# A change to a kernel

A Trainium2 kernel in Tile. Each change is traced through the code before it is run; then its result is given, and at the end why.

## The inputs

From the reference program:

~~~python
kernel_name = 'mk_conv_seq_d2_conv_nchw1024_94f0dd'
~~~

The reference program's inputs, by name, type and shape:

~~~text
x: float32 [4, 1024, 32, 32]
L0_conv_w_qkv: float32 [3072, 1024]
L0_conv_b_qkv: float32 [3072]
L0_conv_q_norm_w: float32 [1024]
L0_conv_k_norm_w: float32 [1024]
L0_conv_w_proj: float32 [1024, 1024]
L0_conv_norm_out_w: float32 [1024]
L1_conv_w1: float32 [256, 1024, 1, 1]
L1_conv_b1: float32 [256]
L1_conv_g1: float32 [256]
L1_conv_be1: float32 [256]
L1_conv_w2: float32 [256, 256, 3, 3]
L1_conv_b2: float32 [256]
L1_conv_g2: float32 [256]
L1_conv_be2: float32 [256]
L1_conv_w3: float32 [1024, 256, 1, 1]
L1_conv_b3: float32 [1024]
L1_conv_g3: float32 [1024]
L1_conv_be3: float32 [1024]
L1_conv_residual_scale: float32 [1]
~~~

## The kernel

This version passes the check below. Parts that the changes do not touch are left out, as marked.

~~~python
from collections import deque
from contextlib import ExitStack
import numpy as np
import concourse.bass as bass
import concourse.tile as tile
from concourse import mybir
from concourse.masks import make_identity
from concourse._compat import with_exitstack
F32 = mybir.dt.float32
AF = mybir.ActivationFunctionType
ALU = mybir.AluOpType
AX = mybir.AxisListType
PSUM = bass.MemoryType.PSUM
DRAM = bass.MemoryType.DRAM
P = 128
B, C, H, W = 4, 1024, 32, 32
N = H * W
NT = C // P
HD = 64
NHP = C // (2 * HD)
CH = 512
NCH = N // CH
# ... lines 23 to 41 left out
NH = NT // 2
# ... lines 43 to 47 left out
QT = CH // 2
# ... lines 49 to 59 left out
def program(ctx, tc, x, wblk, w2, w3, vecs, cos, sin, out, bad):
# ... lines 61 to 64 left out
    dram = ctx.enter_context(tc.tile_pool(name=f"dram{u}", bufs=1, space=DRAM))
    x1d = dram.tile([NT, P, B * N], F32, name=f"x1d{u}")
    h1d = dram.tile([NPT, P, B * N], F32, name=f"h1d{u}")
# ... lines 68 to 105 left out
    h2stats = const.tile([P, NPT, B * NCH, nc.vector.BN_STATS_DIM], F32, name="h2stats")
    h1stats = const.tile([P, NPT, B * NCH, nc.vector.BN_STATS_DIM], F32, name="h1stats")
    wd = dram.tile([4 * NG, len(SUMS), P, NH * P], F32, name=f"wd{u}")
    wd2 = dram.tile([4, len(OUTER), len(SUMS), P, CH], F32, name=f"wd2{u}")
    dens = dram.tile([P, CH], F32, name=f"dens{u}")
    inv_d = dram.tile([3 * B, N], F32, name=f"inv_d{u}")
    norms_done = list(range(3 * B))
    with tc.tile_pool(name=f"st{u}", bufs=2) as st, ExitStack() as s:
        tp = s.enter_context(tc.tile_pool(name=f"tp{u}", bufs=1))
# ... lines 115 to 118 left out
        acc = s.enter_context(tc.tile_pool(name=f"acc{u}", bufs=2))
# ... lines 120 to 122 left out
        cosT = tp.tile([P, N], F32, tag="cos", name="cosT")
        sinT = tp.tile([P, N], F32, tag="sin", name="sinT")
# ... lines 125 to 133 left out
        half = [slice(c * CH, (c + 1) * CH) for c in range(NCH)]
        psum = {}
        open_pools = ExitStack()
        def psum_for(stage):
            open_pools.close()
            psum.clear()
            sizes = {
                "proj": [("o1", [P, CH], 4), ("o2", [P, CH], 4)],
                "att": [("sc", [P, 2, CH], 3), ("cx", [P, 2, CH], 1)],
            }[stage]
            for name, shape, bufs in sizes:
                pool = open_pools.enter_context(
                    tc.tile_pool(name=f"{name}{u}{nc.next_id()}", bufs=bufs, space=PSUM, reuse_waits="tile")
# ... lines 147 to 151 left out
        def temp(name):
            return tmp.tile([P, CH], F32, tag="tmp", name=name)
# ... lines 154 to 158 left out
        def chunk(name):
            return wring.tile([P, NH, P], F32, tag="w", name=name)
        def flat(t):
            return t.rearrange("p a b -> p (a b)")
        def block(base, f, ih, name):
            t = chunk(f"w_{name}")
            nc.sync.dma_start(flat(t), wblk[base + f][:, ih * NH * P : (ih + 1) * NH * P])
# ... lines 166 to 180 left out
        later, waiting = [], deque()
# ... lines 182 to 184 left out
        def after(n, step):
            later.append((pace["at"] + n, step))
# ... lines 187 to 202 left out
        def sums(ts, bs, i):
            at, low = slice(i, i + 2), slice(i + NH, i + NH + 2)
# ... lines 205 to 210 left out
        def queue_sums(ts, bs):
            for i in range(0, NH, 2):
                waiting.append((7 * TT, lambda i=i: sums(ts, bs, i)))
        def project(b, base, bs, ts, outs, bias, squares, tag, w1=None):
            right = {
                "A11": lambda i: bs[:, i, half[0]], "A12": lambda i: bs[:, i + NH, half[0]],
                "S2": lambda i: ts[1][:, i, :], "S1": lambda i: ts[0][:, i, :],
                "S3": lambda i: bs[:, i, half[1]], "S4": lambda i: bs[:, i + NH, half[1]],
                "A22": lambda i: ts[2][:, i, :],
            }
            def product(o, w, name, first, last):
                r = right[name]
                for i in range(NH):
                    nc.tensor.matmul(
                        o, w[:, i, :], r(i), start=first and i == 0, stop=last and i == NH - 1,
# ... lines 226 to 282 left out
        def quarters(of, ob, tb, oq, tq, tokens=False):
            if tokens:
                return of[:, 4 * tb + 2 * tq : 4 * tb + 2 * tq + 2, ob * CH + oq * QT : ob * CH + (oq + 1) * QT]
            return of[:, 4 * ob + 2 * oq : 4 * ob + 2 * oq + 2, tb * CH + tq * QT : tb * CH + (tq + 1) * QT]
        def quarter(t, base, k, oq, iq, queue=nc.sync):
# ... lines 288 to 291 left out
            else:
                at = base + ob * NG + 2 * oq
                src = wblk[at : at + 2][:, :, ih * CH + iq * QT : ih * CH + (iq + 1) * QT]
# ... lines 295 to 307 left out
        def prepare_blocks(base, g, alloc, queue):
            a11, a12, a21, a22 = a = alloc(f"blk_{base}_{g}")
            for i, t in enumerate(a):
                ih = i % 2
                queue.dma_start(t, wblk[base + g + NG * (i // 2)][:, ih * NH * P : (ih + 1) * NH * P])
# ... lines 313 to 350 left out
        def project2(b, which, base, right, room, spare, first, dest, tokens, tag, ready):
# ... lines 352 to 393 left out
            def whole(c, h):
                ob, tb = (int(i) - 1 for i in c)
                if tokens:
                    return dest[:, 4 * tb + 2 * h : 4 * tb + 2 * h + 2, ob * CH : (ob + 1) * CH]
# ... lines 398 to 402 left out
            def outer_done(k):
# ... lines 404 to 407 left out
                if k in finished:
                    ready(finished[k])
# ... lines 410 to 466 left out
        def qk_proj(b, base, bs, ts, bias, dst, tag, w1=None, two=None, bias_later=False):
# ... lines 468 to 486 left out
            def ready(c):
# ... lines 488 to 496 left out
            project2(b, two[0], base, *two[1:], dst, False, tag, ready)
# ... lines 498 to 514 left out
                if k < 2:
                    e[3 - k] = quarters(dest, 0, 1, 1, 1 - k, tokens)
                    return e[0], e[1], e[2], e[3]
                return e[0], e[1], right(k, 0, 1), e[2 + k % 2]
            def spare(k, oq, tq):
                return right(1, k % 2, 1) if (oq, tq) == (0, 1) else right(1, oq, 0)
            return right, room, spare
        def beside(bs, ts, units, odd):
            def room(k):
                at = 8 + 4 * ((k + odd) % 2)
                return units[at : at + 4]
            def spare(k, oq, tq):
                return units[2 * (k % 2)] if (oq, tq) == (0, 1) else units[4 + 2 * oq]
            return operand(bs, ts), room, spare
        def inverse_rms(total, eps, scale, name, then):
            r = temp(f"rms_{name}")[:, :QT]
            row = inv_d[norms_done.pop(0)]
            def root():
                o = bank("o2" if name in ("q_0", "k_0") else "o1", f"ss_{name}")[:, :QT]
                for q in range(4):
                    nc.tensor.matmul(
                        o[q * QH : (q + 1) * QH, :], ones[:, :QH], total[:, q * QT : (q + 1) * QT],
                        start=True, stop=True,
                    )
                nc.scalar.activation(r, o, AF.Sqrt, bias=eps, scale=scale)
                after(0.5, invert)
            def invert():
                spend(3 * TT)
                nc.vector.reciprocal(r, r)
                nc.gpsimd.dma_start(row.rearrange("(q t) -> q t", q=4), r[::QH, :])
                nc.gpsimd.dma_start(total, row.partition_broadcast(P))
                after(2.5, then)
            after(4, root)
        def rope(b, dst, total, eps, scale, w, tag, biased=True):
            def tables():
                for t in (sinT, cosT):
                    nc.vector.tensor_tensor(t, t, total, ALU.mult)
            def turn(f):
                k, other = dst[:, f, :], big_temp(f"{tag}s_{b}_{f}")
                for i, (t, table) in enumerate(((other, sinT), (k, cosT))):
                    if w is not None:
                        nc.vector.scalar_tensor_tensor(t, k, w[i][:, f : f + 1], table, ALU.mult, ALU.mult)
                    elif biased:
                        nc.vector.tensor_tensor(t, k, table, ALU.mult)
                    else:
                        nc.vector.scalar_tensor_tensor(t, k, col("bq", f), table, ALU.add, ALU.mult)
                for i in range(2):
                    nc.gpsimd.dma_start(dst[i::2, f, :], other[1 - i :: 2, :], accum_op=ALU.add)
                if f == NT - 1 and (b, tag) != (B - 1, "k"):
                    load_tables(nc.gpsimd)
                    pace["tables"] = pace["at"] + 3.7
            def then():
                if pace["at"] < pace["tables"]:
                    after(pace["tables"] - pace["at"], then)
                    return
                waiting.append((4 * TT, tables))
                for f in range(NT):
                    waiting.append((4 * TT, lambda f=f: turn(f)))
            inverse_rms(total, eps, scale, f"{tag}_{b}", then)
        def shifts(q_all, k_all, n, hp, c):
            rows = []
            for j in range(2):
                d = slice(j * HD, (j + 1) * HD)
                row = temp(f"row_{n}_{j}")[0:1, :]
                for t in range(CH // P):
                    sc = bank("sc", f"sm_{n}_{j}_{t}")
                    q = q_all[d, hp, c * CH + t * P : c * CH + (t + 1) * P]
                    for kh in range(N // CH):
                        nc.tensor.matmul(sc[:, kh], q, k_all[d, hp, half[kh]], start=True, stop=True)
                    m = acc.tile([P, 1], F32, tag="m", name=f"m_{n}_{j}_{t}")
                    nc.vector.tensor_reduce(m, sc.rearrange("p a k -> p (a k)"), AX.X, ALU.max, negate=True)
                    o = bank("sc", f"mt_{n}_{j}_{t}")[:, 0]
                    nc.tensor.matmul(o[0:1, :P], m, ident, start=True, stop=True)
                    nc.vector.tensor_copy(row[:, t * P : (t + 1) * P], o[0:1, :P])
                rows.append(row)
            return rows
        def mean_of_v(q_all, c, hp, w, engine=nc.gpsimd):
            cx = q_all[:, hp, half[c]]
            nc.vector.tensor_tensor(cx, cx, w, ALU.mult)
            engine.tensor_scalar(cx, cx, col("bv", hp), None, ALU.add)
# ... lines 595 to 601 stand in the diff
                for t in range(N // P):
                    p = probs_[:, t]
                    sc = bank("sc", f"sc_{n}_{t}")
                    for keys in (low, high):
                        for j, d in enumerate((low, high)):
                            nc.tensor.matmul(
                                sc[keys, j], k_all[d, hp, t * P + keys.start : t * P + keys.stop], q_all[d, hp, at],
                                start=True, stop=bad is not None,
                            )
                    if bad is None:
                        for j in range(2):
                            nc.tensor.matmul(sc[:, j], ones[0:1, :], rows[j], start=False, stop=True)
                    nc.scalar.activation(p, sc, AF.Exp)
                    if t == 1:
                        if late:
                            late.pop(0)()
                        if fold and hp % 2 == 0:
                            d_ = fold[hp // 4][:, hp % 4 // 2 * 2 : hp % 4 // 2 * 2 + 2, :]
                        else:
                            d_ = acc.tile([P, 2, CH], F32, tag="tot", name=f"den_{n}")
                    if t == 3:
                        load_parts()
                    if t == 1:
                        nc.vector.tensor_tensor(d_, probs[0], p, ALU.add)
                    elif t > 1:
                        nc.vector.tensor_tensor(d_, d_, p, ALU.add)
                    probs.append(p)
                if (c, hp) == (NCH - 1, NHP - 1):
                    then()
                o = bank("cx", f"cx_{n}")
                for t in range(N // P):
                    for j in range(2):
                        h0 = (2 * hp + j) * HD
                        for i, keys in enumerate((low, high)):
                            nc.tensor.matmul(
                                o[j * HD : (j + 1) * HD, i], v[keys, t, h0 : h0 + HD], probs[t][keys, j],
                                start=(t == 0), stop=(t == N // P - 1),
                            )
                cx = q_all[:, hp, at]
                nc.scalar.copy(cx, o[:, 0])
                if b == 0 and (c, hp) != (NCH - 1, NHP - 1):
                    other = temp(f"cx_{n}")
                    nc.scalar.copy(other, o[:, 1])
# ... lines 645 to 659 stand in the diff
                    slow.pop(0)()
                if waiting:
                    next_waiting()
                slots = NCH * NHP - 1
                if extra and steps_in_all == 0 and hp > 0:
                    extra.pop(0)()
                for _ in range(len(extra) - -(-steps_in_all * max(slots - 1 - c * NHP - hp, 0) // slots) if steps_in_all else 0):
                    extra.pop(0)()
                if contexts:
                    nc.vector.tensor_tensor(contexts[0][0], *contexts.pop(0), ALU.add)
                if eights and eights[0][0] <= c * NHP + hp:
                    eights.pop(0)[1]()
                if hp % 2 == 0 or fold:
                    continue
                if (c, hp) == (NCH - 1, NHP - 1):
                    last_inverses(b, c, hp, n, sums_of_four(n, sums_), ready)
                else:
                    late.append(lambda n=n, hp=hp, ds=sums_: inverses(b, c, hp, n, sums_of_four(n, ds), ready))
                sums_ = []
        def sums_of_four(n, sums_):
            if n == f"0_{NCH - 1}_{NHP - 1}":
                bank("sc", f"skip_{n}")
            dn = bank("sc", f"dn_{n}")[:, 0]
            for i, d_ in enumerate(sums_):
                for j in range(2):
                    q = slice((2 * i + j) * QH, (2 * i + j + 1) * QH)
                    nc.tensor.matmul(dn[q, :], ones[:, :QH], d_[:, j], start=True, stop=True)
            return dn
        half_done, eights = [], []
        low, high = slice(0, P // 2), slice(P // 2, P)
        def halve(hp, d_, home):
            if hp % 2 == 0:
                nc.gpsimd.dma_start(home[low], home[high], accum_op=ALU.add)
# ... lines 693 to 713 stand in the diff
            few = st.tile([P, 8 * CH // P], F32, tag="few", name=f"few_{n}")[:, :per]
            rows = dens[k : k + rows_, :].rearrange("r (a t) -> (r a) t", t=per)
            nc.sync.dma_start(few, rows)
            return few, rows
        def inverses(b, c, hp, n, dn, ready):
            r = temp(f"rec_{n}")
            k = 2 * ((b * NCH + c) * NHP + hp - 1)
            nc.scalar.copy(r, dn)
            few, rows = to_few(n, k, 4, r[::QH, :])
            def invert():
                nc.vector.reciprocal(few, few)
                nc.sync.dma_start(rows, few)
                spread(c, hp, n, ready, [dens[k + j : k + j + 3 : 2, :] for j in range(2)])
            half_done.append((0, invert))
        def last_inverses(b, c, hp, n, dn, ready):
            k = 2 * ((b * NCH + c) * NHP + hp - 1)
            r = temp(f"rec_{n}")
            nc.scalar.copy(r, dn)
            nc.vector.reciprocal(r, r)
            nc.gpsimd.dma_start(dens[k : k + 4, :], r[::QH, :])
            spread(c, hp, n, ready, [dens[k + j : k + j + 3 : 2, :] for j in range(2)], nc.gpsimd)
        def spread(c, hp, n, ready, rows, queue=nc.sync):
            w = big_temp(f"inv_{n}")
            for j in range(2):
                queue.dma_start(
                    w[j * HD : (j + 1) * HD, :].rearrange("p (i t) -> p i t", i=2), rows[j].partition_broadcast(HD)
                )
            for i in range(2):
                ready.append((c, hp - 1 + i, w[:, half[i]]))
        def o_norm(b, total, ys):
            def norm(f):
                y = ys[:, f, :]
                nc.vector.scalar_tensor_tensor(y, y, col("ow", f), total, ALU.mult, ALU.mult)
                nc.gpsimd.dma_start(x1d[f, :, b * N : (b + 1) * N], y)
            def then():
                waiting.extend([(2 * TT, lambda f=f: norm(f)) for f in range(NT)])
            inverse_rms(total, eps_rms, 1.0 / C, f"y_{b}", then)
        def last_norm(b, total, ys):
            def norm(f):
                y = ys[:, f, :]
                nc.vector.scalar_tensor_tensor(y, y, col("ow", f), total, ALU.mult, ALU.mult)
                nc.gpsimd.dma_start(y, x[b, f * P : (f + 1) * P, :], accum_op=ALU.add)
                if f == NT - 1:
                    for i in range(NT):
                        nc.gpsimd.dma_start(x1d[i, :, b * N : (b + 1) * N], ys[:, i, :])
            def then():
                waiting.extend([(2 * TT, lambda f=f: norm(f)) for f in range(NT)])
            inverse_rms(total, eps_rms, 1.0 / C, f"y_{b}", then)
        def conv1_weights(name):
            return [[block(W1, f, ih, f"c1_{name}_{f}_{ih}") for ih in range(2)] for f in range(NPT)]
        def conv1(b, f, c, w, ys, then=None):
            o = bank("o2", f"c1_{b}_{c}_{f}")
            for i in range(NT):
                ih, ii = divmod(i, NH)
                nc.tensor.matmul(
                    o, w[f][ih][:, ii, :], ys[:, i, half[c]], start=(i == 0), stop=(i == NT - 1)
                )
                if i == NH - 1:
                    product_done()
            h = temp(f"h1_{b}_{c}_{f}")
            nc.scalar.activation(h, o, AF.Identity, bias=col("b1", f))
            def done():
                keep_h1(b, f, c, h)
                if then is not None:
                    then()
            after(1, done)
            product_done()
        def keep_h1(b, f, c, h):
            nc.vector.bn_stats(h1stats[:, f, b * NCH + c, :], h)
            nc.sync.dma_start(h1d[f, :, b * N + c * CH : b * N + (c + 1) * CH], h)
        def conv1_sums(w):
            (a11, a12), (a21, a22) = w
            s2, s1, s3, s4 = (chunk(f"c1_{o}") for o in SUMS)
            nc.vector.tensor_tensor(s1, a21, a22, ALU.add)
            nc.vector.tensor_tensor(s2, s1, a11, ALU.subtract)
            nc.vector.tensor_tensor(s3, a11, a21, ALU.subtract)
            nc.vector.tensor_tensor(s4, a12, s2, ALU.subtract)
            return s2, s1, s3, s4
        def t_sums(ys, t1, t2, i, steps=range(4)):
            at, low = slice(i, i + 2), slice(i + NH, i + NH + 2)
# ... lines 794 to 797 left out
        def four(o, wt, rows, first, last):
            for i in range(NH):
                nc.tensor.matmul(
                    o, wt[:, i, :], rows(i), start=first and i == 0, stop=last and i == NH - 1,
                    skip_group_check=True,
                )
        def conv1_first(b, ys, w):
# ... lines 805 to 810 left out
            four(o2, w[0][1], lambda i: ys[:, i + NH, half[0]], True, True)
# ... lines 812 to 816 left out
        def conv1_rest(b, ys, w, ss, t1, t2):
# ... lines 818 to 838 left out
            four(o2, ss[3], lambda i: ys[:, i + NH, half[1]], False, True)
# ... lines 840 to 845 left out
            four(o, w[1][1], lambda i: ys[:, i + NH, half[0]], False, True)
# ... lines 847 to 862 left out
        def filters():
# ... lines 864 to 872 left out
            steps.append(load)
            two = [tp.tile([P, 2, CH], F32, tag=n, name=f"u2_{n}") for n in ("cos", "sin")]
# ... lines 875 to 879 left out
            for dy in range(3):
                r = raw[dy]
                steps.append(lambda r=r: sums_of(r[:, 0], r[:, 1], r[:, 3], r[:, 2]))
            for h in range(2):
                js = slice(2 * h, 2 * h + 2)
                steps.append(lambda h=h, js=js: sums_of(*(raw[dy][:, js] for dy in range(3)), two[h]))
# ... lines 886 to 894 left out
        def t_tiles(b):
            return [tp.tile([P, NH, CH], F32, tag=f"T{i}", name=f"t{i}_{b}") for i in range(3)]
# ... lines 897 to 904 left out
        def pieces_of(tile, cols=NCH):
# ... lines 906 to 914 left out
            ]
            for which, base in enumerate((WQ, WV, WP, WK))
        }
        def blocks_of(base):
            return [lambda alloc, queue, g=g: prepare_blocks(base, g, alloc, queue) for g in range(NG)]
        vector_and_act = {mybir.EngineType.DVE, mybir.EngineType.Activation}
        regions = ExitStack()
        regions.enter_context(tc.manual_schedule(engines=vector_and_act))
        psum_for("proj")
        xs = {0: x_tile(0)}
        ts = {0: t_tiles(0)}
        w1 = [chunk("w_q_0_0_0")]
        for i in range(NH):
            if i < 2:
                part = slice(0, 1) if i == 0 else slice(1, NH)
                src = wblk[WQ][:, : NH * P].rearrange("p (a b) -> p a b", a=NH)
                nc.sync.dma_start(w1[0][:, part, :], src[:, part, :])
            load_x(0, 0, (i,))
        warm = bank("o2", "warm")
        for _ in range(6):
            nc.tensor.matmul(warm[:, :P], ones, ones, start=True, stop=True)
        w1 += [block(WQ, g, 0, f"q_0_{g}_0") for g in range(1, NG)]
        load_x(0, 0, range(NH, NT))
        w1 += [block(WQ, g, 1, f"q_0_{g}_1") for g in range(NG)]
        load_x(0, 1)
        load_tables(nc.sync)
        queue_sums(ts[0], xs[0])
        room = v_room("rq_0")
        for b in range(B):
            units = units_of(room)
            q_all = kv.tile([P, NT, N], F32, tag="q", name=f"q_{b}")
            two2 = None
            if b > 0:
                two2 = [beside(xs[b], ts[b], units, odd) for odd in (1, 0)]
                two2.append(in_place(xs[b], ts[b], room, True))
                ahead.append(two2[1][:2])
            two = (0, *two2[0], False) if b > 0 else None
            if b == 0:
                unused = kp.tile([P, NT, N], F32, tag="k", name="unused")
                parts = [
                    lambda alloc, queue, g=g: prepare_blocks(WV, g, stay(room, g), queue) for g in range(NG)
                ]
                weight_parts(parts + [parts_of[WV][k] for k in (0, 1, 6)], 8, 2.4, 4, pieces_of(unused))
            elif b == 1:
                weight_parts([parts_of[WK][5]], 13, 0, 4, pieces_of(room[:, : NT // 2, :]))
            tq = qk_proj(b, WQ, xs[b], ts[b], "bq", q_all, "q", w1 if b == 0 else None, two, True)
            rope(b, q_all, tq, eps_q, HD / C, None, "q", b == 0)
            k_all = kp.tile([P, NT, N], F32, tag="k", name=f"k_{b}")
            if b > 0:
                ahead.append(two2[2][:2])
            two = (3, *two2[1], False) if b > 0 else None
            if b == 0:
                for i, k in enumerate((2, 3, 4, 5)):
                    after(1 + 3 * i, prepare_there(1, k, room))
                weight_parts([parts_of[WQ][0]], 14, 0, 4, pieces_of(room[:, : NT // 2, :]))
            tk = qk_proj(b, WK, xs[b], ts[b], "bk", k_all, "k", None, two)
            rope(b, k_all, tk, eps_rms, 1.0 / C, (wqk_other, wqk), "k")
            v = room
            if b == 0:
                two2 = [None, None, in_place(xs[b], ts[b], room, True)]
                weight_parts([parts_of[WQ][k] for k in (6, 2)], 13.5, 5, 4, pieces_of(ts[b][1], 1))
            project2(b, 1, WV, *two2[2], b == 0, v, True, "v", lambda c: None)
            rest(leave=4 if b > 0 else 2)
            psum_for("att")
            todo = []
            if b == 0:
                todo = blocks_of(WP) + [parts_of[WP][k] for k in (0, 1, 6, 2, 3, 4, 5)]
                todo += [parts_of[WQ][k] for k in (1, 3, 4, 5)] + [parts_of[WK][k] for k in (0, 1, 6, 2, 3, 4)]
            made = []
            def load_parts():
                while todo and len(made) < 2:
                    made.append(todo.pop(0)(pieces, nc.sync))
            extra = [lambda: made.pop(0)()] * len(todo)
            load_parts()
            late, ready, steps_in_all = [], [], len(extra)
            def add_residual(f, b=b - 1):
                nc.gpsimd.dma_start(
                    x1d[f, :, b * N : (b + 1) * N], x[b, f * P : (f + 1) * P, :], accum_op=ALU.add
                )
            slow = [lambda: None] * 3 + [lambda f=f: add_residual(f) for f in range(NT)] if b > 0 else []
# ... lines 995 to 1001 stand in the diff
                two += [2, *in_place(q_all, tc_, yt[b], False), False]
                for part in range(2):
                    inner_sums(two[1], two[2], 0, part)
            for c in range(NCH):
                if (b, c) == (B - 1, NCH - 1):
                    extra = filters()
                attention(
                    b, c, q_all, k_all, v, probs_, late, ready, extra, slow, steps_in_all, load_parts, fold[c], then
                )
            psum_for("proj")
            room = v_room(f"to_{b}")
            tc_ += [
                room[:, 2 * i : 2 * i + 2, :].rearrange("p a (c t) -> p (a c) t", c=NCH) for i in range(3)
            ]
            def means(q_all=q_all, ready=ready):
                for r in ready:
                    mean_of_v(q_all, *r, nc.vector)
            after(1, lambda q=q_all, t=tc_: sums(t, q, 0))
            after(3, means)
            after(4, lambda q=q_all, t=tc_: sums(t, q, 2))
            if b + 1 < B:
                xs[b + 1] = x_tile(b + 1)
                ts[b + 1] = t_tiles(b + 1)
                rows = (0, 1, 4, 5, 2, 3, 6, 7)
                for j in range(NT):
                    for c in range(NCH):
                        after(
                            3 + 1.5 * j + 0.75 * c,
                            lambda b=b, i=rows[j], c=c: load_x(b + 1, c, (i,), nc.scalar),
                        )
                for i in range(0, NH, 2):
                    def queue(b=b, i=i):
                        waiting.append((7 * TT, lambda: sums(ts[b + 1], xs[b + 1], i)))
                    after(3 + 1.5 * (2 * i + 3) + 2, queue)
            else:
                back = {1: x_tile(b + 1)}
                for j, i in enumerate((0, 1, 4, 5, 2, 3, 6, 7)):
                    after(5 + 1.5 * j, lambda i=i: read_back(1, (i,), nc.scalar))
                t1 = room[:, 3 * NT // 4 :, :].rearrange("p a (c t) -> p (a c) t", c=NCH)
                t2 = {}
                def first_sums(i):
                    t2[i] = big_temp(f"t2_1_{i}").rearrange("p (a t) -> p a t", a=2)
                    t_sums(back[1], t1[:, i : i + 2, :], t2[i], i, range(3))
                for i in range(0, NH, 2):
                    after(15 + 3 * i, lambda i=i: waiting.append((5 * TT, lambda: first_sums(i))))
            if b + 1 < B:
                ahead.append(beside(xs[b + 1], ts[b + 1], units_of(room), 1)[:2])
            ty = qk_proj(b, WP, q_all, tc_, None, yt[b], "y", None, two)
            if b + 1 < B:
                o_norm(b, ty, yt[b])
            else:
                last_norm(b, ty, yt[b])
        w = conv1_weights("last")
        back[2] = kv.tile([P, NT, N], F32, tag="q", name="back")
        read_back(2)
        back[0] = v_room("back")
        read_back(0)
        ss = conv1_sums(w)
        conv1_first(1, back[1], w)
        for i in range(0, NH, 2):
            t_sums(back[1], None, t2[i], i, range(3, 4))
        room1, sums2 = t1, t2
        rows1, rows2 = (lambda i: room1[:, i, :]), (lambda i: sums2[i // 2 * 2][:, i % 2, :])
        for b, nxt in ((1, 2), (2, 0), (0, None)):
            steps = conv1_rest(b, back[b], w, ss, rows1, rows2)
            for _ in range(2):
                next(steps)
            if nxt is not None:
                ys, new = back[nxt], {}
                conv1_first(nxt, ys, w)
                for i in range(0, NH, 2):
                    new[i] = big_temp(f"t2_{nxt}_{i}").rearrange("p (a t) -> p a t", a=2)
                    t_sums(ys, ys[:, i : i + 2, half[0]], new[i], i)
            for _ in steps:
                pass
            if nxt is not None:
                rows1 = lambda i, ys=ys: ys[:, i, half[0]]
                rows2 = lambda i, new=new: new[i // 2 * 2][:, i % 2, :]
        rest()
        if bad is not None:
            dt = temp("dens")
            nc.sync.dma_start(dt, dens)
# ... lines 1084 to 1153 left out
        for f in range(NPT):
            for c in range(NCH):
                then = (first_channels, other_channels)[f] if c == NCH - 1 else None
                conv1(B - 1, f, c, w, yt[B - 1], then)
# ... lines 1158 to 1170 left out
        def start_banks(b, f, h):
            banks[b, f, h] = [ps.tile([P, CH], F32, tag="mm", name=f"c2{q}_{b}_{f}_{h}") for q in "xy"]
        def copies(b, f, h):
            out = []
            for q, o in zip("xy", banks[b, f, h]):
                t = temp(f"c2{q}_{b}_{f}_{h}")
                nc.scalar.copy(t, o)
                out.append(t)
            banks[b, f, h] += out
        def outputs(b, f, h):
            ox, oy, m1, m2 = banks[b, f, h]
            n = nq[h] = acc.tile([P, 2, CH], F32, tag="tot", name=f"n_{b}_{f}_{h}")
# ... lines 1183 to 1195 left out
            for c in range(NCH):
                nc.vector.bn_stats(h2stats[:, f, b * NCH + c, :], y[:, half[c]])
            if b == B - 1:
                n2 = norm_of(h2stats[:, f], col("g2", f), col("be2", f), f"2_{f}")
                for i in range(B):
# ... lines 1201 to 1205 left out
        w3t = [[chunk(f"w3_{k}_{g}") for g in range(NT // NH)] for k in range(NPT)]
        x1 = {}
        homes = {}
        def x1_home(f):
            if f % 4 not in homes:
                if f % 4 < 2:
                    t = vp.tile([P, B, N], F32, tag=f"V0{f % 4}", name=f"x1_{f}")
                    homes[f % 4] = [t[:, b] for b in range(B)]
                else:
                    homes[f % 4] = []
                    for tag in (("T0", "T1"), ("T2", "cos", "sin"))[f % 4 - 2]:
                        t = tp.tile([P, 2 if tag[0] == "T" else 1, N], F32, tag=tag, name=f"x1_{f}_{tag}")
                        homes[f % 4] += [t[:, i] for i in range(t.shape[1])]
            return homes[f % 4]
        def load_x1(f):
            for b in range(B):
# ... lines 1222 to 1224 left out
        for b in range(B):
            steps = []
            if b + 1 < B:
# ... lines 1228 to 1250 left out
            if b + 2 < B:
# ... lines 1252 to 1254 left out
            if b == 0:
                for k in range(NPT):
                    for g in range(NT // NH):
                        src = w3.rearrange("p (k f) -> p k f", k=NPT)
                        nc.sync.dma_start(flat(w3t[k][g]), src[:, k, g * NH * P : (g + 1) * NH * P])
            if b == 0 and bad is not None:
                o = ps.tile([P, CH], F32, tag="mm", name="fit")
                nc.tensor.matmul(o[0:1, 0:1], lim[0], ones[:, 0:1], start=True, stop=True)
                nc.vector.tensor_scalar(bad, o[0:1, 0:1], -1.0, float(P), ALU.mult, ALU.add)
            if b == B - 1:
# ... lines 1265 to 1267 left out
        h3s = [vp.tile([P, B, N], F32, tag=f"V1{i}", name=f"h3_{i}") for i in range(2)]
# ... lines 1269 to 1277 left out
        for f in range(NT):
            if f > 0 and f + 2 < NT:
                load_x1(f + 2)
            stats = st.tile([P, B * NCH, nc.vector.BN_STATS_DIM], F32, tag="s3", name=f"s3_{f}")
            os = [ps.tile([P, CH], F32, tag="mm", name=f"c3_{f}_{i}") for i in range(B * NCH)]
            order = [(i, k) for i in range(B * NCH) for k in range(NPT)]
            if f == 0:
                order = [(i, k) for k in range(NPT) for i in range(B * NCH)]
            for i, k in order:
                b, c = divmod(i, NCH)
                nc.tensor.matmul(
                    os[i], w3t[k][f // NH][:, f % NH, :], h2[b, k][:, half[c]],
# ... lines 1290 to 1296 left out
                if f > 0 and 1 <= i < 1 + B:
                    residual(f - 1, i - 1, norms[f - 1][0], whole)
                if f > 0 and 2 <= i < 2 + B:
# ... lines 1300 to 1303 left out
        for b in range(B):
# ... lines 1305 to 1330 left out
def kernel(**inputs):
# ... lines 1332 to 1346 left out
    given = {
        "x": a["x"].reshape(B, C, N),
# ... lines 1349 to 1359 left out
    for name, v in given.items():
        v = np.ascontiguousarray(v)
        arrays[f"in_{name}_dram"] = v
        args.append(nc.dram_tensor(f"in_{name}_dram", v.shape, mybir.dt.from_np(v.dtype), kind="ExternalInput").ap())
    args.append(nc.dram_tensor("out_0_dram", (B, C, N), F32, kind="ExternalOutput").ap())
# ... lines 1365 to 1367 left out
    return r.results[0]["out_0_dram"].reshape(B, C, H, W)
~~~

## The check

Each version is built for the chip and then run in the instruction-level simulator with its race detector on. The run must end, and the outputs must be finite and agree with the reference within bounds. A version can fail by a data race, a semaphore race, a deadlock, NaN or inf, wrong values, a read of memory that it has not written, or a refusal by the build. The simulator fills memory that was never written with NaN and refuses most reads of bytes that still belong to an earlier tile. Tile gives a tile its slot at its first write; tiles of one tag take their slots in the order in which the code first writes them, while other ready work may be reordered; a deadlock over slots is found when the kernel is built.

## Change 1, to the kernel above

~~~diff
--- before.py
+++ after.py
@@ -595,7 +595,9 @@
         def attention(b, c, q_all, k_all, v, probs_, late, ready, extra, slow, steps_in_all, load_parts, fold, then):
             at = half[c]
             sums_, contexts = [], []
+            homes = fold
             for hp in range(NHP):
+                fold = homes if homes and hp // 4 < len(homes) else None
                 n = f"{b}_{c}_{hp}"
                 rows = shifts(q_all, k_all, n, hp, c) if bad is None else None
                 probs = []
@@ -645,15 +647,19 @@
                     nc.gpsimd.dma_start(cx, other, accum_op=ALU.add)
                 else:
                     contexts.append((cx, o[:, 1]))
-                sums_.append(d_)
-                if hp % 2 == 1:
+                if not fold:
+                    sums_.append(d_)
+                if hp % 2 == 1 or (c, hp) == (NCH - 1, NHP - 2) and b > 0:
                     for r in ready:
                         mean_of_v(q_all, *r)
                     ready.clear()
                 if fold:
                     halve(hp, d_, fold[hp // 4][:, hp % 4 // 2 * 2 : hp % 4 // 2 * 2 + 2, :])
                     if hp % 4 == 3:
-                        eights.append((hp + 2, lambda n=n, hp=hp: sum_of_eight(b, n, hp, fold[hp // 4], ready)))
+                        home = fold[hp // 4]
+                        eights.append(
+                            (c * NHP + hp + 2 - c, lambda n=n, hp=hp, home=home: sum_of_eight(b, c, n, hp, home, ready))
+                        )
                 if half_done and half_done[0][0] <= c * NHP + hp:
                     half_done.pop(0)[1]()
                 if slow:
@@ -693,21 +699,21 @@
             else:
                 nc.gpsimd.dma_start(home[high], d_[high])
                 nc.gpsimd.dma_start(home[high], d_[low], accum_op=ALU.add)
-        def sum_of_eight(b, n, hp, home, ready):
+        def sum_of_eight(b, c, n, hp, home, ready):
             dn = bank("sc", f"dn_{n}")[:, 0]
             for i in range(4):
                 nc.tensor.matmul(dn[i * QH : (i + 1) * QH, :], halves, home[:, i, :], start=True, stop=True)
             r = temp(f"rec_{n}")
             nc.scalar.copy(r, dn)
-            k = 2 * b * NCH * NHP + 2 * (hp - 3)
+            k = 2 * ((b * NCH + c) * NHP + hp - 3)
             few, rows = to_few(n, k, 8, r[:: QH // 2, :])
             def invert():
                 nc.vector.reciprocal(few, few)
                 nc.sync.dma_start(rows, few)
                 for i in range(2):
                     at = k + 4 * i
-                    spread(0, hp - 2 + 2 * i, n + f"_{i}", ready, [dens[at : at + 2, :], dens[at + 2 : at + 4, :]])
-            half_done.append((hp + 3, invert))
+                    spread(c, hp - 2 + 2 * i, n + f"_{i}", ready, [dens[at : at + 2, :], dens[at + 2 : at + 4, :]])
+            half_done.append((c * NHP + hp + 3 - c, invert))
         def to_few(n, k, rows_, r):
             nc.sync.dma_start(dens[k : k + rows_, :], r)
             per = rows_ * CH // P
@@ -995,7 +1001,8 @@
             probs_ = xp.tile([P, N // P, 2, CH], F32, tag="x", name=f"p_{b}")
             fold = [None, None]
             if b > 0:
-                fold[0] = [tp.tile([P, NH, CH], F32, tag=t, name=f"den_{b}_{t}") for t in ("T0", "T2")]
+                fold[0] = homes = [tp.tile([P, NH, CH], F32, tag=t, name=f"den_{b}_{t}") for t in ("T0", "T2")]
+                fold[1] = homes[:1] if b + 1 < B else None
             tc_, two = [], []
             def then(b=b, q_all=q_all, tc_=tc_, two=two):
                 yt[b] = kp.tile([P, NT, N], F32, tag="k", name=f"y_{b}")
~~~

### Trace

1. The diff hunk by hunk.
 - Loop head: `homes = fold`, then `fold` is chosen per `hp` from `len(homes)`.
 - Loop tail: `sums_` grows only without a fold. `ready` is also drained at (c, hp) = (1, 6) for b > 0. `eights` now binds `home` and `c`, with due time `c*NHP+hp+2-c`.
 - `sum_of_eight`: takes `c`, and the `dens` row base, the `spread` target and the due time of `half_done` follow it.
 - Batch loop: `fold[1] = homes[:1]` for b + 1 < B, so the tag T0 tile serves c = 1 as well. The other tags touched are "tot", "few", the `sc` banks and the `temp`/`big_temp` tiles.

2. Which heads fold? NHP = 1024/128 = 8 and NCH = 2.
 - For b = 0, `homes` is None in both halves, so `fold` is None throughout.
 - For b = 1, 2 and c = 0, len is 2 and hp//4 is 0 or 1, so every head folds, as before.
 - For b = 1, 2 and c = 1, len is 1: hp 0..3 fold and hp 4..7 do not.
 - For b = 3 and c = 1, `fold[1]` stays None.
 - `fold` and `homes` are local to `attention`. The `homes` assigned in the batch loop belongs to `program` and is replaced by `homes = {}` before `x1_home` uses it. No stale name is read.

3. Does a mixed half corrupt `sums_`? With `if not fold: sums_.append(d_)`, heads 0..3 add nothing. At hp = 5 the list is [den4, den5]. `sums_of_four` gives quadrants (2i+j)*QH for i, j in 0..1, which is four 32-row blocks. `sums_ = []` follows, and hp = 7 has [den6, den7]. An unconditional append would have given six entries and partitions beyond 128, so the guard is needed and is present.

4. Late binding: the old lambda read `fold[hp // 4]` when called. The c = 0, hp = 7 entry is called during c = 1, but it belongs to the first call's closure. By then that call's `fold` no longer matters, because `home=home` is a default argument. `b` and `c` are parameters of that call and are not rebound in its printed lines. Closed.

5. Queue times for b = 1, with position c*8+hp.
 - c = 0, hp = 3: the eight is due at 5 and `invert` at 6; `ready` is drained at 7.
 - c = 0, hp = 7: due 7+2 = 9 (c = 1, hp = 1); `invert` due 10 (hp = 2); drained at hp = 3.
 - c = 1, hp = 3: due 8+3+2-1 = 12 (hp = 4); `invert` due 8+3+3-1 = 13 (hp = 5); drained at hp = 6 by the new clause.
 - hp = 5: `late` fires at hp = 6, t = 1. It pushes (0, invert), which is popped at the end of hp = 6 and drained at hp = 7.
 - hp = 7: `last_inverses` fills `ready`, and `means` uses it.
 - Every head from 0 to 7 of c = 1 is scaled once: 0..3 at hp = 6, 4 and 5 at hp = 7, 6 and 7 in `means`. `half_done` never has a future entry blocking a due one past its own step, and both lists end empty.

6. For b = 3, c = 1, what does the extra drain find at hp = 6? The hp = 3 `inverses` run at hp = 4 and drain at hp = 5. The hp = 5 inverse is popped after the drain in step hp = 6. `ready` is empty at that drain, so nothing changes.

7. `dens` rows: k = 2*((b*2+c)*8+hp-3). For c = 0 this equals the old formula. For b = 1, c = 1, hp = 3: 2*(24+0) = 48, rows 48..55. For b = 2: 2*40 = 80, rows 80..87. `inverses` at hp = 5, b = 2 uses 2*(40+4) = 88, rows 88..91. No overlap, and all lie below 128. `per` = 8*512/128 = 32 equals the declared width of "few".

8. Do rows map to the right heads? `spread(c, hp-2+2*i, ...)` with hp = 3 gives second-head numbers 1 and 3. `ready.append((c, hp - 1 + i, ...))` then yields 0, 1 and 2, 3, with the column `half[c]` in `mean_of_v`. Had the literal 0 remained, c = 0 would have been scaled twice; it was replaced.

9. Reuse of T0 contents. In c = 1, hp = 0, t = 1 writes `home[:, 0:2]` on VectorE. The last reader of the earlier contents is the c = 0, hp = 3 `sum_of_eight`, issued at position 5, which precedes it in program order on the same tile, so a tracked dependency orders them. Slots 0:2 come from hp 0 and 1, and slots 2:4 from hp 2 and 3. An even head folds high onto low, then an odd head overwrites high and accumulates low. All 128 rows of all four slots are written before the matmuls against `halves` at position 12. The accumulating DMAs share bytes with a plain DMA; the Trainium skill's DMA page says to wait for the earlier DMA's semaphore there, and these are separate accesses to tracked tiles, so waits exist.

10. Does T0 clash with another tile? `ts[b]` is last used by the projections before attention. `ts[b + 1] = t_tiles(b + 1)` is created after both `attention` calls, and its `sums` come later still. T0 is released after the matmuls at position 12, so no tile of the tag waits on something later. For b = 3 `filters()` runs in c = 1 and its tiles are partly left out, but `if b + 1 < B else None` keeps c = 1 off T0 there.

11. Could slots deadlock?
 - Tag "tot" has bufs 2. Fold heads 1 and 3 take slots freed by the DMAs in `halve`. Heads 4 and 5 take both. At hp = 6, t = 1, `late.pop(0)()` reads both before den6 is written.
 - `late` is empty for hp 0..4 in this half, since the fold `continue` skips the append, and `if late:` guards it.
 - The two `inv` tiles made at hp = 5 are consumed at hp = 6 before the hp = 5 `spread` makes another. The peak is therefore two, as in c = 0. The `big_temp` definition is left out, but `sum_of_eight` already held two in c = 0.
 - `r` at hp = 6 is a `temp` written while those two tiles live. The passing c = 0 also writes `temp` tiles only when shifts are on, so this pairing is new. Whether `big_temp` shares that tag is left out, but `r`'s next reader is only the `to_few` DMA.

12. PSUM: `dn` uses one `sc` tile and four quadrants of one bank, each with `start=True`. The Trainium skill's PSUM page says a `first_mm` clears the bits per bank and 32-partition quadrant, so the four groups do not disturb each other. The `sc` count for the heads of c = 1 falls from four `dn` tiles to three; slot rotation shifts, but the first-write order still equals code order.

13. `then()` at hp = 7 may read q_all through `inner_sums`. Heads 0..3 of c = 1 were formerly scaled by hp = 5 and are now scaled at hp = 6, still before `then()` in program order. Without the new clause they would have been scaled at hp = 7 after it. Each `contexts` addition runs within its own step, so `cx` of heads 0..3 is whole before hp = 6.

14. Weighing: no index, ordering or lifetime fault was found. The riskiest access is the second filling of T0 with its `ready` entries. It is closed by `home=home` together with the extra drain at (NCH - 1, NHP - 2). Residual doubt lies in the left-out `temp` and `big_temp` rings, where a slot cycle would show as a deadlock. The forecast is a pass.

Verdict before the run: it passes the check (chance of passing: 87 in 100).

### Result

The version passed the check. It also gave the right result on a Trainium2 chip.

## Why change 1 passed

A near version deadlocked:

~~~text
DeadlockException: Deadlock detected!
Tile w_y_3_1_1_14422 (needed by I-14429, InstDMACopy from kernel.py::295) is waiting for a slot of tag 'w' of pool 'wringf' (bufs=8); all of that tag's slots are held by w_y_3_0_0_14377, w_y_3_0_1_14378, w_y_3_0_2_14379, w_y_3_0_3_14380, w_y_3_0_4_14381, w_y_3_0_5_14382, w_y_3_0_6_14383, w_y_3_1_0_14421.
Tile back_14862 (needed by I-14863, InstDMACopy from kernel.py::898) is waiting for a slot of tag 'q' of pool 'kvf' (bufs=1); all of that tag's slots are held by q_3_11211.
Tile t0_w2_13507 (needed by I-13697, InstDMACopy from kernel.py::876) is waiting for a slot of tag 'T0' of pool 'tpf' (bufs=1); all of that tag's slots are held by den_3_T0_12718.
[cut]
~~~

From that version to this one:

~~~diff
--- before.py
+++ after.py
@@ -1003,5 +1003,5 @@
             if b > 0:
                 fold[0] = homes = [tp.tile([P, NH, CH], F32, tag=t, name=f"den_{b}_{t}") for t in ("T0", "T2")]
-                fold[1] = homes[:1]
+                fold[1] = homes[:1] if b + 1 < B else None
             tc_, two = [], []
             def then(b=b, q_all=q_all, tc_=tc_, two=two):
~~~

The place most likely to break is tag `T0` of the pool with `bufs=1`, which now holds the `den` tile into c = 1. For b = 1 and 2, the second filling is read by `sum_of_eight` at position 8 + 3 + 2 - 1 = 12 (hp = 4), and the next tiles of the tag, from `t_tiles(b + 1)`, are created only after both `attention` calls.

For b = 3, `extra = filters()` is set at c = 1. There `steps_in_all` is 0, since `todo` is empty for b > 0, so `extra.pop(0)()` runs one step at each head from hp = 1. `homes[:1] if b + 1 < B else None` therefore makes b = 3 use plain `tot` tiles in c = 1, and the last use of `den_3_T0` is the c = 0 sum at position 5.

The near version dropped that condition. Its message says `t0_w2_13507` waits for tag `T0`, held by `den_3_T0_12718`. The `load` step, whose body is left out, likely writes `t0_w2` at hp = 1, before the fold's reads at hp = 4. The waits on tags `w` and `q` likely follow from that block. The deciding rule, from the stated check and the message, is that a later tile of a one-slot tag cannot be written before the holder's last access, so the build deadlocks when that access itself has to wait behind the write.

The trace in hindsight. The forecast was right. Step 10 decided it: the condition "keeps c = 1 off T0 there", which the near version's run confirms. It rested partly on the left-out body of `filters()`.

Step 11 is false in "writes `temp` tiles only when shifts are on": `sum_of_eight` calls `r = temp(...)` at positions 5 and 9 whether or not shifts run.

Step 4 tested the easy entry. The c = 1, hp = 3 entry is called at hp = 4, when `fold` is already None, so `home=home` is essential there.

Step 11's doubt about the left-out `temp` and `big_temp` rings is settled for slots by the build passing. Step 13 rests on left-out lines for what `inner_sums` reads.

To carry over. When a tile of a one-slot tag is kept in use for longer, check each batch, the last one especially, for other work that writes a new tile of that tag before the kept tile's last read.
